# A change to a kernel

A Trainium2 kernel in raw Bass. Each change is traced through the code before it is run; then its result is given, and at the end why.

## The inputs

From the reference program:

~~~python
kernel_name = 'mk_adj_resnorm_d1_adj_r2_140dd7'
~~~

The reference program's inputs, by name, type and shape:

~~~text
x: float32 [32, 256, 256]
adj: float32 [32, 256, 256]
L0_gnn_W1: float32 [512, 256]
L0_gnn_b1: float32 [512]
L0_gnn_gamma: float32 [512]
L0_gnn_beta: float32 [512]
L0_gnn_W2: float32 [256, 512]
L0_gnn_b2: float32 [256]
~~~

## The kernel

This version passes the check below. Parts that the changes do not touch are left out, as marked.

~~~python
import concourse.bass as bass
from concourse import mybir
from contextlib import ExitStack
def hypergraph_kernel(nc, x, adj, w1, b1, gamma, beta, w2, b2, out):
    f32 = mybir.dt.float32
    f32r = mybir.dt.float32r
    bf16 = mybir.dt.bfloat16
    ALU = mybir.AluOpType
    ACT = mybir.ActivationFunctionType
    AX = mybir.AxisListType
    P = nc.NUM_PARTITIONS
    N, C, D = x.shape
    DH = w1.shape[0]
    B = C // P
    HB = DH // P
    EPS = 1e-5
# ... lines 17 to 26 stand in the diff
    ctx = ExitStack()
    with ctx:
        def sb(name, shape, dt=f32):
            return ctx.enter_context(nc.sbuf_tensor(name, shape, dt))
        def ps(name, shape):
            return ctx.enter_context(nc.psum_tensor(name, shape, f32))
        def sem(name):
            return ctx.enter_context(nc.semaphore(name))
        ident = sb("ident", [P, P])
        ident_16 = sb("ident_16", [P, P], bf16)
        w1_nat = sb("w1_nat", [P, HB, D])
# ... lines 38 to 40 left out
        w2t = sb("w2t", [P, HB, D])
        w2g_hi = sb("w2g_hi", [P, HB, D], f32r)
        w2g_lo = sb("w2g_lo", [P, HB, D], f32r)
        gamma_col = sb("gamma_col", [P, HB])
        beta_col = sb("beta_col", [P, HB])
        beta_wide = sb("beta_wide", [P, HB, P])
        ones = sb("ones", [P, P])
        b1_all = sb("b1_all", [P, DH])
        b2_all = sb("b2_all", [P, B, D])
        beta_w2 = sb("beta_w2", [P, B, D])
        row0_nat = sb("row0_nat", [N, C])
        row0_rest = sb("row0_rest", [P, B, 2, N])
        row0_cut = sb("row0_cut", [P, B, N, PARTS], bf16)
        row0_now = sb("row0_now", [P, RING, B, PARTS], bf16)
        minus_half = sb("minus_half", [P, B])
        adj_in = sb("adj_in", [P, RING, B, C])
        x_in = sb("x_in", [P, RING, B, D])
        H = sb("H", [P, RING, B, C], f32r)
        H16 = sb("H16", [P, B, C], bf16)
        HT16 = sb("HT16", [P, B, C], bf16)
        HT = sb("HT", [P, RING, B, C], f32r)
        skip = sb("skip", [P, RING, B, D])
        counts = sb("counts", [P, RING, 2, B])
        recips = sb("recips", [P, RING, 2, B])
        dn = sb("dn", [P, RING, B])
        clamp = sb("clamp", [P, 2, B])
        x_hi = sb("x_hi", [P, B, D], f32r)
        x_lo = sb("x_lo", [P, B, D], f32r)
        m_hi = sb("m_hi", [P, B, D], f32r)
        m_lo = sb("m_lo", [P, B, D], f32r)
# ... lines 71 to 76 left out
        mv_h = sb("mv_h", [P, B, 2])
        var_h = sb("var_h", [P, B])
        rstd_h = sb("rstd_h", [P, B])
        minus_mean_h = sb("minus_mean_h", [P, B])
        t_hi = sb("t_hi", [P, B, HB, P], f32r)
        t_lo = sb("t_lo", [P, B, HB, P], f32r)
        y_sum = sb("y_sum", [P, B, D])
        y_hi = sb("y_hi", [P, B, D], f32r)
# ... lines 85 to 104 stand in the diff
        b1_in = sem("b1_in")
        scales_in = sem("scales_in")
        b2_in = sem("b2_in")
        setup_pool = sem("setup_pool")
        ident_made = sem("ident_made")
        w1_turned = sem("w1_turned")
        w1hi_made = sem("w1hi_made")
        w1lo_made = sem("w1lo_made")
# ... lines 113 to 115 left out
        w2_kept = sem("w2_kept")
        w2hi_made = sem("w2hi_made")
        w2lo_made = sem("w2lo_made")
        beta_spread = sem("beta_spread")
        bias_done = sem("bias_done")
# ... lines 121 to 124 left out
        xhi_made = sem("xhi_made")
        xlo_made = sem("xlo_made")
# ... lines 127 to 157 left out
        ysum_made = sem("ysum_made")
        yhi_made = sem("yhi_made")
        ylo_made = sem("ylo_made")
        p_done = sem("p_done")
        phi_made = sem("phi_made")
        plo_made = sem("plo_made")
        o_done = sem("o_done")
        res_made = sem("res_made")
        bno_made = sem("bno_made")
# ... lines 167 to 173 stand in the diff
            return cut.bitcast(f32)
        block = ctx.enter_context(nc.Block())
        @block.sync
        def _(sp):
            def load(n, r, again):
                if again:
                    sp.wait_ge(h_made, n - RING + 1)
                sp.dma_start(adj_in[:, r], adj_rows[n]).then_inc(adj_loaded[r], 16)
                if again:
                    sp.wait_ge(xhi_made, n - RING + 1)
# ... lines 184 to 192 stand in the diff
            load(1, 1, False)
            sp.dma_start(b1_all[:], b1.partition_broadcast(P)).then_inc(b1_in, 16)
            sp.dma_start(w2_nat[:], w2.rearrange("(b p) h -> p b h", p=P)).then_inc(w2_in, 16)
            sp.dma_start(gamma_col[:], gamma.rearrange("(b p) -> p b", p=P),
                         allow_slow_non_contiguous=True).then_inc(scales_in, 16)
            sp.dma_start(beta_col[:], beta.rearrange("(b p) -> p b", p=P),
                         allow_slow_non_contiguous=True).then_inc(scales_in, 16)
            for b in range(B):
                sp.dma_start(b2_all[:, b], b2.partition_broadcast(P)).then_inc(b2_in, 16)
            for n in range(2, RING):
                load(n, n, False)
# ... lines 204 to 217 stand in the diff
            pool.memset(ones[:], 1.0).then_inc(setup_pool, 1)
            pool.memset(minus_half[:], -0.5).then_inc(setup_pool, 1)
            pool.wait_ge(setup_pool, 3)
            pool.affine_select(out=ident[:], in_=ident[:], compare_op=ALU.not_equal, fill=1.0, base=0,
                               pattern=[[-1, P]], channel_multiplier=1).then_inc(setup_pool, 1)
            def cut_x(n, r, arrived):
                pool.wait_ge(x_loaded[r], arrived)
                pool.wait_ge(xhi_made, n + 1)
                pool.tensor_tensor(x_lo[:], x_in[:, r], read(x_hi[:]), ALU.subtract).then_inc(xlo_made, 1)
            def add_skip(n, r):
                pool.wait_ge(doubled, n + 1)
                pool.tensor_tensor(skip[:, r], skip[:, r], b2_all[:], ALU.add).then_inc(skip_made, 1)
            def cut_y(n):
                pool.wait_ge(yhi_made, n + 1)
                pool.tensor_tensor(y_lo[:], y_sum[:], read(y_hi[:]), ALU.subtract).then_inc(ylo_made, 1)
            def normalise_hidden(n, b):
# ... lines 234 to 237 left out
                pool.tensor_scalar(var_h[:, b:b + 1], mv_h[:, b, 1:2], EPS, None, ALU.add).then_inc(rstdh_steps, 1)
                pool.wait_ge(rstdh_steps, 3 * k + 1)
                pool.tensor_tensor(rstd_h[:, b:b + 1], var_h[:, b:b + 1], minus_half[:, 0:1],
                                   ALU.pow).then_inc(rstdh_steps, 1)
                pool.tensor_scalar(minus_mean_h[:, b:b + 1], mv_h[:, b, 0:1], -1.0, None,
                                   ALU.mult).then_inc(rstdh_steps, 1)
                steps = settled(pool, 3 * k + 3)
                pool.wait_ge(setup_pool, 1)
# ... lines 246 to 277 stand in the diff
                step(i, i, 0, before=i >= 1, three_before=i >= 3)
# ... lines 279 to 286 stand in the diff
                act.wait_ge(x_loaded[r], arrived)
                act.activation(x_hi[:], x_in[:, r], ACT.Copy).then_inc(xhi_made, 1)
            def keep_ht(n, r):
                act.wait_ge(ht_turned, n + 1)
                for b in range(B):
                    act.activation(HT[:, r, b], ht_ps[:, b], ACT.Copy,
                                   accum_out=counts[:, r, 0, b:b + 1]).then_inc(ht_made, 1)
            def pick_row0(n, r):
                act.activation(row0_now[:, r], row0_cut[:, :, n, :], ACT.Copy).then_inc(row0_copied, 1)
            def double(n, r):
                act.activation(skip[:, r], x_in[:, r], ACT.Copy, scale=2.0).then_inc(doubled, 1)
            def copy_h(n, r):
                act.wait_ge(h_made, n + 1)
# ... lines 300 to 311 stand in the diff
                for b in range(B):
                    act.activation(m_hi[:, b], ma_ps[:, b], ACT.Copy,
                                   scale=recips[:, r, 0, b:b + 1]).then_inc(mhi_made, 1)
            def cut_a(n):
                act.wait_ge(a_done, n + 1)
                act.activation(a_hi[:], ma_ps[:], ACT.Copy).then_inc(ahi_made, 1)
            def relu(n, b):
                act.wait_ge(pre_made, B * n + b + 1)
                act.activation(act_h[:, b], pre[:, b], ACT.Relu).then_inc(relu_made, 1)
            def cut_t(n, b):
                act.wait_ge(t_turned, B * n + b + 1)
                act.activation(t_hi[:, b], t_ps[:, b], ACT.Copy).then_inc(thi_made, 1)
# ... lines 324 to 333 stand in the diff
                act.wait_ge(w2_kept, B)
# ... lines 335 to 376 stand in the diff
            for b in range(B):
                act.wait_ge(w1_turned, b + 1)
                act.activation(w1t_hi[:, b], z_ps[:, b], ACT.Copy).then_inc(w1hi_made, 1)
            act.wait_ge(row0_steps, 5)
            pick_row0(0, 0)
            cut_a(0)
            cut_x(1, 1, 16)
            step(0, 0, 0, before=False, two_before=False, three_before=False, setup=True)
            for i in range(1, FIRST):
                step(i, i, 0, two_before=i >= 2, three_before=i >= 3)
# ... lines 387 to 395 stand in the diff
                dve.wait_ge(adj_loaded[r], arrived)
                dve.tensor_scalar(H[:, r], adj_in[:, r], 0.0, None, ALU.not_equal).then_inc(h_made, 1)
            def clamp_counts(n, r):
                dve.wait_ge(ht_made, B * (n + 1))
                dve.tensor_scalar(clamp[:, 0], counts[:, r, 0], TINY, None, ALU.max).then_inc(be_clamped, 1)
            def invert_counts(n, r):
                dve.wait_ge(be_clamped, n + 1)
                dve.reciprocal(recips[:, r, 0], clamp[:, 0]).then_inc(be_made, 1)
            def sum_degrees(n, r):
                dve.wait_ge(deg_done, n + 1)
                dve.tensor_reduce(counts[:, r, 1], ht_ps[:, :, 0:PARTS], AX.X, ALU.add).then_inc(deg_summed, 1)
# ... lines 407 to 409 left out
            def invert_degrees(n, r):
                dve.wait_ge(deg_clamped, n + 1)
                dve.reciprocal(recips[:, r, 1], clamp[:, 1]).then_inc(deg_inverted, 1)
            def node_scale(n, r):
                dve.wait_ge(deg_inverted, n + 1)
                dve.scalar_tensor_tensor(out=dn[:, r], in0=counts[:, r, 1], scalar=0.0, in1=recips[:, r, 1],
                                         op0=ALU.is_gt, op1=ALU.mult).then_inc(dn_made, 1)
            def cut_m(n, r):
                dve.wait_ge(mhi_made, B * (n + 1))
                for b in range(B):
                    dve.scalar_tensor_tensor(out=m_lo[:, b], in0=ma_ps[:, b], scalar=recips[:, r, 0, b:b + 1],
                                             in1=read(m_hi[:, b]), op0=ALU.mult,
                                             op1=ALU.subtract).then_inc(mlo_made, 1)
            def cut_a(n):
                dve.wait_ge(ahi_made, n + 1)
                dve.tensor_tensor(a_lo[:], ma_ps[:], read(a_hi[:]), ALU.subtract).then_inc(alo_made, 1)
            def scale_z(n, r, b):
                dve.wait_ge(dn_made, n + 1)
                dve.wait_ge(z_done, B * n + b + 1)
                dve.scalar_tensor_tensor(out=pre[:, b], in0=z_ps[:, b], scalar=dn[:, r, b:b + 1],
                                         in1=b1_all[:], op0=ALU.mult, op1=ALU.add).then_inc(pre_made, 1)
            def hidden_stats(n, b):
                dve.wait_ge(relu_made, B * n + b + 1)
                dve.bn_stats(bn_h[:, b], act_h[:, b]).then_inc(bnh_made, 1)
            def hidden_moments(n, b):
                k = settled(dve, B * n + b + 1)
                dve.wait_ge(ident_made, 1)
                dve.wait_ge(bnh_made, k)
                dve.bn_aggr(mv_h[:, b], bn_h[:, b]).then_inc(mvh_made, 1)
            def cut_t(n, b):
                dve.wait_ge(thi_made, B * n + b + 1)
                dve.tensor_tensor(t_lo[:, b], t_ps[:, b], read(t_hi[:, b]), ALU.subtract).then_inc(tlo_made, 1)
# ... lines 442 to 480 stand in the diff
                                             in1=read(w2g_hi[:, b]), op0=ALU.mult,
                                             op1=ALU.subtract).then_inc(w2lo_made, 1)
                dve.wait_ge(bias_done, 1)
# ... lines 484 to 550 stand in the diff
            dve.tensor_copy(row0_cut[:, :, :, 1], row0_rest[:, :, 0]).then_inc(row0_steps, 1)
            dve.wait_ge(row0_steps, 3)
            dve.tensor_tensor(row0_rest[:, :, 1], row0_rest[:, :, 0], row0_cut[:, :, :, 1],
# ... lines 554 to 561 stand in the diff
                dve.wait_ge(w1hi_made, b + 1)
                dve.tensor_tensor(w1t_lo[:, b], z_ps[:, b], read(w1t_hi[:, b]), ALU.subtract).then_inc(w1lo_made, 1)
            cut_a(0)
            sum_degrees(0, 0)
# ... lines 566 to 571 stand in the diff
                step(i, i, 0, two_before=i >= 2)
# ... lines 573 to 580 stand in the diff
                for k, (lhs, rhs) in enumerate(pairs):
                    mm = pe.matmul(out, lhs, rhs, start=start and k == 0, stop=stop and k == len(pairs) - 1)
                return mm
            def turn_h(n, r, reused):
                pe.wait_ge(h16_made, n + 1)
                if reused:
                    pe.wait_ge(deg_summed, n)
                for e in range(B):
                    for b in range(B):
                        mm = product(ht_ps[:, e, b * P:(b + 1) * P], [(H16[:, b, e * P:(e + 1) * P], ident_16[:])])
                mm.then_inc(ht_turned, 1)
            def edge_sums(n, r):
                pe.wait_ge(xhi_made, n + 1)
                pe.wait_ge(xlo_made, n + 1)
                for e in range(B):
                    mm = product(ma_ps[:, e], [(H[:, r, b, e * P:(e + 1) * P], part[:, b])
                                               for part in (x_hi, x_lo) for b in range(B)])
                mm.then_inc(m_done, 1)
            def degrees(n, r):
                pe.wait_ge(row0_copied, n + 1)
                pe.wait_ge(ht16_made, n + 1)
                for b in range(B):
                    mm = product(ht_ps[:, b, 0:PARTS], [(HT16[:, e, b * P:(b + 1) * P], row0_now[:, r, e])
                                                        for e in range(B)])
                mm.then_inc(deg_done, 1)
            def node_sums(n, r):
                pe.wait_ge(mhi_made, B * (n + 1))
                pe.wait_ge(mlo_made, B * (n + 1))
                for d in range(B):
                    mm = product(ma_ps[:, d], [(part[:, e, d * P:(d + 1) * P], HT[:, r, e])
                                               for part in (m_hi, m_lo) for e in range(B)])
                mm.then_inc(a_done, 1)
            def hidden(n, reused):
                pe.wait_ge(ahi_made, n + 1)
                pe.wait_ge(alo_made, n + 1)
                for b in range(B):
                    if reused:
                        pe.wait_ge(pre_made, B * n + b - 1)
                    mm = product(z_ps[:, b], [(a[:, d, b * P:(b + 1) * P], w[:, d])
                                              for a, w in ((a_hi, w1t_hi), (a_hi, w1t_lo), (a_lo, w1t_hi))
                                              for d in range(B)])
                    mm.then_inc(z_done, 1)
            def turn_t(n, b):
                pe.wait_ge(norm_made, B * n + b + 1)
                for h in range(HB):
                    mm = pe.transpose(t_ps[:, b, h], norm_h[:, b, h * P:(h + 1) * P], ident[:])
                mm.then_inc(t_turned, 1)
            def project(n):
                for b in range(B):
                    pe.wait_ge(thi_made, B * n + b + 1)
                    product(y_ps[:, b], [(t_hi[:, b, h], w[:, h]) for w in (w2g_hi, w2g_lo) for h in range(HB)],
                            stop=False)
# ... lines 633 to 653 stand in the diff
                for b in range(B):
# ... lines 655 to 690 stand in the diff
            pe.wait_ge(row0_in, 16)
            for b in range(B):
                mm = pe.transpose(y_ps[:, b, 0:N], row0_nat[:, b * P:(b + 1) * P], ident[0:N, 0:N])
            mm.then_inc(row0_turned, 1)
            edge_sums(0, 0)
            pe.wait_ge(w1_in, 16)
            for b in range(B):
                for h in range(HB):
                    mm = pe.transpose(z_ps[:, b, h * P:(h + 1) * P], w1_nat[:, h, b * P:(b + 1) * P], ident[:])
# ... lines 700 to 705 stand in the diff
                step(i, i, two_before=i >= 2)
# ... lines 707 to 714 stand in the diff
    import concourse.bacc as _bacc
    from concourse import mybir as _mybir
    from concourse.bass_utils import run_bass_kernel_spmd as _run
    nc = _bacc.Bacc("TRN2", target_bir_lowering=False, num_devices=1)
    arrays, args = {}, []
    for name in _INS:
        a = _np.ascontiguousarray(inputs[name])
# ... lines 722 to 728 left out
~~~

## The check

Each version is built for the chip and then run in the instruction-level simulator with its race detector on. The run must end, and the outputs must be finite and agree with the reference within bounds. A version can fail by a data race, a semaphore race, a deadlock, NaN or inf, wrong values, a read of memory that it has not written, or a refusal by the build. The simulator fills memory that was never written with NaN and refuses most reads of bytes that still belong to an earlier tile.

## Change 1, to the kernel above

~~~diff
--- before.py
+++ after.py
@@ -17,10 +17,10 @@
     PARTS = 3
     TINY = 1.2e-38
     RING = 4
-    FIRST = 4
-    LOOPS = (N - FIRST) // RING - 1
+    FIRST = 5
+    LOOPS = (N - FIRST) // RING
     LAST = FIRST + RING * LOOPS
-    assert (B, HB) == (2, 4) and N % RING == 0 and LAST == N - RING
+    assert (B, HB) == (2, 4) and N % RING == 0 and LAST == N - 3
     x_rows = x.rearrange("n (p b) d -> n p b d", b=B)
     adj_rows = adj.rearrange("n (p b) e -> n p b e", b=B)
     out_rows = out.rearrange("n (p b) d -> n p b d", b=B)
@@ -85,20 +85,21 @@
         y_lo = sb("y_lo", [P, B, D], f32r)
         p_hi = sb("p_hi", [P, B, D], f32r)
         p_lo = sb("p_lo", [P, B, D], f32r)
-        res = sb("res", [P, B, D])
-        bn_o = sb("bn_o", [P, B, 6])
-        mv_o = sb("mv_o", [P, B, 2])
-        var_o = sb("var_o", [P, B])
-        rstd_o = sb("rstd_o", [P, B])
-        minus_mean_o = sb("minus_mean_o", [P, B])
-        shift_o = sb("shift_o", [P, B])
-        fin = sb("fin", [P, B, D])
+        res = sb("res", [P, 2, B, D])
+        bn_o = sb("bn_o", [P, 2, B, 6])
+        mv_o = sb("mv_o", [P, 2, B, 2])
+        var_o = sb("var_o", [P, 2, B])
+        rstd_o = sb("rstd_o", [P, 2, B])
+        minus_mean_o = sb("minus_mean_o", [P, 2, B])
+        shift_o = sb("shift_o", [P, 2, B])
+        fin = sb("fin", [P, 2, B, D])
         ht_ps = ps("ht_ps", [P, B, C])
         ma_ps = ps("ma_ps", [P, B, C])
         y_ps = ps("y_ps", [P, B, D])
         po_ps = ps("po_ps", [P, B, D])
         z_ps = ps("z_ps", [P, B, DH])
         t_ps = ps("t_ps", [P, B, HB, P])
+        last_po_ps, last_p_hi, last_p_lo = z_ps[:, :, 0:D], x_hi, x_lo
         w1_in = sem("w1_in")
         w2_in = sem("w2_in")
         row0_in = sem("row0_in")
@@ -167,7 +168,7 @@
         mvo_made = sem("mvo_made")
         rstdo_steps = sem("rstdo_steps")
         fin_made = sem("fin_made")
-        stored = sem("stored")
+        stored = [sem("stored_even"), sem("stored_odd")]
         def settled(engine, value):
             return value if isinstance(value, int) else engine.to_reg(value)
         def read(cut):
@@ -184,9 +185,9 @@
                     sp.wait_ge(xlo_made, n - RING + 1)
                     sp.wait_ge(doubled, n - RING + 1)
                 sp.dma_start(x_in[:, r], x_rows[n]).then_inc(x_loaded[r], 16)
-            def store(n):
+            def store(n, q):
                 sp.wait_ge(fin_made, 2 * (n + 1))
-                sp.dma_start(out_rows[n], fin[:]).then_inc(stored, 16)
+                sp.dma_start(out_rows[n], fin[:, q]).then_inc(stored[q], 16)
             load(0, 0, False)
             sp.dma_start(row0_nat[:], adj[:, 0, :]).then_inc(row0_in, 16)
             sp.dma_start(w1_nat[:], w1.rearrange("(b p) d -> p b d", p=P)).then_inc(w1_in, 16)
@@ -204,14 +205,15 @@
             for n in range(RING, 2 * RING):
                 load(n, n - RING, True)
                 if n > RING:
-                    store(n - RING - 1)
+                    store(n - RING - 1, (n - RING - 1) % 2)
             with sp.Fori(2, N // RING) as j:
                 for c in range(RING):
                     load(RING * j + c, c, True)
-                    store(RING * j + c - RING - 1)
+                    store(RING * j + c - RING - 1, (c - 1) % 2)
             for n in range(N - RING - 1, N):
-                store(n)
-            sp.wait_ge(stored, 16 * N)
+                store(n, n % 2)
+            for q in range(2):
+                sp.wait_ge(stored[q], 16 * N // 2)
         @block.gpsimd
         def _(pool):
             pool.memset(ident[:], 0.0).then_inc(setup_pool, 1)
@@ -246,32 +248,29 @@
                 pool.wait_ge(rstdh_steps, steps)
                 pool.tensor_scalar(norm_h[:, b], act_h[:, b], minus_mean_h[:, b:b + 1], rstd_h[:, b:b + 1],
                                    ALU.add, ALU.mult).then_inc(norm_made, 1)
-            def out_scale(n):
+            def out_scale(n, q):
                 made = settled(pool, B * (n + 1))
                 pool.wait_ge(setup_pool, 1)
                 pool.wait_ge(mvo_made, made)
-                pool.tensor_scalar(var_o[:], mv_o[:, :, 1], EPS, None, ALU.add).then_inc(rstdo_steps, 1)
+                pool.tensor_scalar(var_o[:, q], mv_o[:, q, :, 1], EPS, None, ALU.add).then_inc(rstdo_steps, 1)
                 pool.wait_ge(rstdo_steps, 4 * n + 1)
-                pool.tensor_tensor(rstd_o[:], var_o[:], minus_half[:], ALU.pow).then_inc(rstdo_steps, 1)
-                pool.tensor_scalar(minus_mean_o[:], mv_o[:, :, 0], -1.0, None, ALU.mult).then_inc(rstdo_steps, 1)
+                pool.tensor_tensor(rstd_o[:, q], var_o[:, q], minus_half[:], ALU.pow).then_inc(rstdo_steps, 1)
+                pool.tensor_scalar(minus_mean_o[:, q], mv_o[:, q, :, 0], -1.0, None, ALU.mult).then_inc(rstdo_steps, 1)
                 pool.wait_ge(rstdo_steps, 4 * n + 3)
-                pool.tensor_tensor(shift_o[:], minus_mean_o[:], rstd_o[:], ALU.mult).then_inc(rstdo_steps, 1)
-            def step(i, c, j, two_after=True, now=True, before=True, three_before=True):
-                last = isinstance(i, int) and i == N - 1
+                pool.tensor_tensor(shift_o[:, q], minus_mean_o[:, q], rstd_o[:, q], ALU.mult).then_inc(rstdo_steps, 1)
+            def step(i, c, j, two_after=True, after=True, before=True, three_before=True):
                 if three_before:
-                    out_scale(i - 3)
-                if now and not last:
+                    out_scale(i - 3, (c - 3) % 2)
+                if after:
                     add_skip(i, c % RING)
-                if now:
-                    normalise_hidden(i, 0)
-                    normalise_hidden(i, 1)
+                normalise_hidden(i, 0)
+                normalise_hidden(i, 1)
                 if before:
                     cut_y(i - 1)
-                if last:
+                if not after:
                     add_skip(i, c % RING)
                 if two_after:
                     cut_x(i + 2, (c + 2) % RING, 16 * (j + (c + 2) // RING + 1))
-            cut_x(0, 0, 16)
             cut_x(1, 1, 16)
             pool.wait_ge(b2_in, 16 * B)
             for i in range(FIRST):
@@ -279,8 +278,10 @@
             with pool.Fori(0, LOOPS) as j:
                 for c in range(FIRST, FIRST + RING):
                     step(RING * j + c, c, j)
-            for i in range(LAST, N + 3):
-                step(i, i, 0, two_after=i + 2 < N, now=i < N, before=i - 1 < N)
+            for i in range(LAST, N):
+                step(i, i, 0, two_after=i + 2 < N, after=i + 1 < N)
+            for n in range(N - 3, N):
+                out_scale(n, n % 2)
         @block.scalar
         def _(act):
             def cut_x(n, r, arrived):
@@ -300,12 +301,12 @@
                 act.activation(H16[:], read(H[:, r]), ACT.Copy).then_inc(h16_made, 1)
             def copy_ht(n):
                 act.activation(HT16[:], ht_ps[:], ACT.Copy).then_inc(ht16_made, 1)
-            def normalise_out(n, b):
+            def normalise_out(n, q, b, pair):
                 act.wait_ge(rstdo_steps, 4 * (n + 1))
-                if not isinstance(n, int) or n > 0:
-                    act.wait_ge(stored, 16 * n)
-                act.activation(fin[:, b], res[:, b], ACT.Identity, bias=shift_o[:, b:b + 1],
-                               scale=rstd_o[:, b:b + 1]).then_inc(fin_made, 1)
+                if not isinstance(n, int) or n > 1:
+                    act.wait_ge(stored[q], 16 * pair)
+                act.activation(fin[:, q, b], res[:, q, b], ACT.Identity, bias=shift_o[:, q, b:b + 1],
+                               scale=rstd_o[:, q, b:b + 1]).then_inc(fin_made, 1)
             def cut_m(n, r):
                 act.wait_ge(be_made, n + 1)
                 act.wait_ge(m_done, n + 1)
@@ -324,10 +325,10 @@
             def cut_y(n):
                 act.wait_ge(ysum_made, n + 1)
                 act.activation(y_hi[:], y_sum[:], ACT.Copy).then_inc(yhi_made, 1)
-            def cut_p(n, r):
+            def cut_p(n, r, p, hi):
                 act.wait_ge(p_done, n + 1)
                 for b in range(B):
-                    act.activation(p_hi[:, b], po_ps[:, b], ACT.Copy,
+                    act.activation(hi[:, b], p[:, b], ACT.Copy,
                                    scale=recips[:, r, 0, b:b + 1]).then_inc(phi_made, 1)
             def cut_w2():
                 act.wait_ge(scales_in, 32)
@@ -335,42 +336,39 @@
                 for b in range(HB):
                     act.activation(w2g_hi[:, b], w2t[:, b], ACT.Copy,
                                    scale=gamma_col[:, b:b + 1]).then_inc(w2hi_made, 1)
-            def step(i, c, j, two_after=True, after=True, now=True, before=True, two_before=True,
-                     three_before=True, setup=False):
-                if now:
-                    double(i, c % RING)
-                if after:
-                    copy_h(i + 1, (c + 1) % RING)
-                if now:
-                    relu(i, 0)
-                if after:
-                    keep_ht(i + 1, (c + 1) % RING)
-                if now:
-                    relu(i, 1)
-                if after:
-                    cut_m(i + 1, (c + 1) % RING)
-                if two_before:
-                    cut_p(i - 2, (c - 2) % RING)
-                if after:
-                    pick_row0(i + 1, (c + 1) % RING)
+            def step(i, c, j, two_after=True, after=True, before=True, two_before=True, three_before=True,
+                     setup=False):
+                this, behind, ahead, far = c % RING, (c - 2) % RING, (c + 1) % RING, (c + 2) % RING
+                double(i, this)
+                if after:
+                    copy_h(i + 1, ahead)
+                relu(i, 0)
+                if after:
+                    keep_ht(i + 1, ahead)
+                relu(i, 1)
+                if after:
+                    cut_m(i + 1, ahead)
+                if two_before:
+                    cut_p(i - 2, behind, po_ps, p_hi)
+                if after:
+                    pick_row0(i + 1, ahead)
                     copy_ht(i + 1)
                 if three_before:
-                    normalise_out(i - 3, 0)
+                    normalise_out(i - 3, (c - 3) % 2, 0, RING // 2 * j + (c - 3) // 2)
                 if after:
                     cut_a(i + 1)
                 if setup:
                     cut_w2()
                 if three_before:
-                    normalise_out(i - 3, 1)
+                    normalise_out(i - 3, (c - 3) % 2, 1, RING // 2 * j + (c - 3) // 2)
                 if before:
                     cut_y(i - 1)
-                if now:
-                    cut_t(i, 0)
-                    cut_t(i, 1)
+                cut_t(i, 0)
+                cut_t(i, 1)
                 if two_after:
-                    cut_x(i + 2, (c + 2) % RING, 16 * (j + (c + 2) // RING + 1))
+                    cut_x(i + 2, far, 16 * (j + (c + 2) // RING + 1))
+            copy_h(0, 0)
             cut_x(0, 0, 16)
-            copy_h(0, 0)
             keep_ht(0, 0)
             copy_ht(0)
             cut_m(0, 0)
@@ -387,9 +385,17 @@
             with act.Fori(0, LOOPS) as j:
                 for c in range(FIRST, FIRST + RING):
                     step(RING * j + c, c, j)
-            for i in range(LAST, N + 3):
-                step(i, i, 0, two_after=i + 2 < N, after=i + 1 < N, now=i < N, before=i - 1 < N,
-                     two_before=i - 2 < N)
+            for i in range(LAST, N):
+                step(i, i, 0, two_after=i + 2 < N, after=i + 1 < N)
+            act.wait_ge(p_done, N - 1)
+            cut_y(N - 1)
+            cut_p(N - 2, (N - 2) % RING, po_ps, p_hi)
+            for b in range(B):
+                normalise_out(N - 3, (N - 3) % 2, b, (N - 3) // 2)
+            cut_p(N - 1, (N - 1) % RING, last_po_ps, last_p_hi)
+            for n in range(N - 2, N):
+                for b in range(B):
+                    normalise_out(n, n % 2, b, n // 2)
         @block.vector
         def _(dve):
             def make_h(n, r, arrived):
@@ -442,39 +448,39 @@
             def add_bias(n):
                 dve.wait_ge(y_done, n + 1)
                 dve.tensor_tensor(y_sum[:], y_ps[:], beta_w2[:], ALU.add).then_inc(ysum_made, 1)
-            def cut_p(n, r):
+            def cut_p(n, r, p, hi, lo):
                 dve.wait_ge(phi_made, B * (n + 1))
                 for b in range(B):
-                    dve.scalar_tensor_tensor(out=p_lo[:, b], in0=po_ps[:, b], scalar=recips[:, r, 0, b:b + 1],
-                                             in1=read(p_hi[:, b]), op0=ALU.mult,
+                    dve.scalar_tensor_tensor(out=lo[:, b], in0=p[:, b], scalar=recips[:, r, 0, b:b + 1],
+                                             in1=read(hi[:, b]), op0=ALU.mult,
                                              op1=ALU.subtract).then_inc(plo_made, 1)
-            def add_up(n, r, b, reused):
+            def add_up(n, r, q, b, o):
                 if b == 0:
                     dve.wait_ge(o_done, n + 1)
                     dve.wait_ge(skip_made, n + 1)
-                    if reused:
-                        dve.wait_ge(fin_made, B * n)
-                dve.scalar_tensor_tensor(out=res[:, b], in0=po_ps[:, b], scalar=dn[:, r, b:b + 1],
+                    if not isinstance(n, int) or n > 1:
+                        dve.wait_ge(fin_made, B * (n - 1))
+                dve.scalar_tensor_tensor(out=res[:, q, b], in0=o[:, b], scalar=dn[:, r, b:b + 1],
                                          in1=skip[:, r, b], op0=ALU.mult, op1=ALU.add).then_inc(res_made, 1)
-            def out_stats(n, b):
+            def out_stats(n, q, b):
                 dve.wait_ge(res_made, B * n + b + 1)
-                dve.bn_stats(bn_o[:, b], res[:, b]).then_inc(bno_made, 1)
-            def out_moments(n):
+                dve.bn_stats(bn_o[:, q, b], res[:, q, b]).then_inc(bno_made, 1)
+            def out_moments(n, q):
                 k = settled(dve, B * (n + 1))
                 dve.wait_ge(ident_made, 1)
                 dve.wait_ge(bno_made, k)
                 for b in range(B):
-                    dve.bn_aggr(mv_o[:, b], bn_o[:, b]).then_inc(mvo_made, 1)
+                    dve.bn_aggr(mv_o[:, q, b], bn_o[:, q, b]).then_inc(mvo_made, 1)
             def keep_w2():
                 for b in range(B):
                     dve.wait_ge(w2_turned, b + 1)
                     dve.tensor_copy(w2t[:, :, b * P:(b + 1) * P], t_ps[:, b]).then_inc(w2_kept, 1)
-            def cut_w2_and_bias():
+            def spread_beta():
                 dve.wait_ge(scales_in, 32)
                 for b in range(HB):
                     dve.tensor_scalar(beta_wide[:, b], ones[:], beta_col[:, b:b + 1], None,
                                       ALU.mult).then_inc(beta_spread, 1)
-                dve.wait_ge(w2_kept, B)
+            def cut_w2_and_bias():
                 for b in range(HB):
                     dve.wait_ge(w2hi_made, b + 1)
                     dve.scalar_tensor_tensor(out=w2g_lo[:, b], in0=w2t[:, b], scalar=gamma_col[:, b:b + 1],
@@ -484,67 +490,68 @@
                 for b in range(B):
                     dve.tensor_copy(beta_w2[:, b], y_ps[:, 0]).then_inc(bias_kept, 1)
                 dve.wait_ge(bias_kept, B)
-            def step(i, c, j, two_after=True, after=True, now=True, before=True, two_before=True, setup=False):
-                last = isinstance(i, int) and i == N - 1
-                this, behind, ahead, far = c % RING, (c - 2) % RING, (c + 1) % RING, (c + 2) % RING
-                if now:
-                    scale_z(i, this, 0)
+            def step(i, c, j, two_after=True, after=True, before=True, two_before=True, setup=False):
+                this, behind, ahead, far, q = c % RING, (c - 2) % RING, (c + 1) % RING, (c + 2) % RING, c % 2
+                scale_z(i, this, 0)
+                if setup:
+                    spread_beta()
                 if before:
                     cut_t(i - 1, 0)
-                if now:
-                    scale_z(i, this, 1)
-                    hidden_stats(i, 0)
-                if before and not last:
+                scale_z(i, this, 1)
+                hidden_stats(i, 0)
+                if before and after:
                     cut_t(i - 1, 1)
                 if after:
                     clamp_counts(i + 1, ahead)
-                if now:
-                    hidden_moments(i, 0)
+                hidden_moments(i, 0)
                 if after:
                     invert_counts(i + 1, ahead)
-                if now:
-                    hidden_stats(i, 1)
+                hidden_stats(i, 1)
                 if after:
                     cut_m(i + 1, ahead)
-                if now:
-                    hidden_moments(i, 1)
-                if last:
+                hidden_moments(i, 1)
+                if not after:
                     cut_t(i - 1, 1)
                 if two_before:
-                    cut_p(i - 2, behind)
-                if setup:
-                    keep_w2()
+                    cut_p(i - 2, behind, po_ps, p_hi, p_lo)
                 if before:
                     add_bias(i - 1)
                 if after:
                     cut_a(i + 1)
                     sum_degrees(i + 1, ahead)
                 if two_before:
-                    add_up(i - 2, behind, 0, not isinstance(i, int) or i > 2)
+                    add_up(i - 2, behind, q, 0, po_ps)
                 if after:
                     clamp_degrees(i + 1, ahead)
                 if two_before:
-                    add_up(i - 2, behind, 1, True)
+                    add_up(i - 2, behind, q, 1, po_ps)
                 if after:
                     invert_degrees(i + 1, ahead)
-                if two_before:
-                    out_stats(i - 2, 0)
+                else:
+                    cut_t(i, 0)
+                    cut_t(i, 1)
+                if two_before:
+                    out_stats(i - 2, q, 0)
                 if after:
                     node_scale(i + 1, ahead)
                 if setup:
                     cut_w2_and_bias()
                 if two_before:
-                    out_stats(i - 2, 1)
+                    out_stats(i - 2, q, 1)
                 if two_after:
                     make_h(i + 2, far, 16 * (j + (c + 2) // RING + 1))
                 if two_before:
-                    out_moments(i - 2)
+                    out_moments(i - 2, q)
             dve.wait_ge(setup_pool, 4)
             dve.tensor_copy(ident_16[:], ident[:]).then_inc(ident_made, 1)
             make_h(0, 0, 16)
+            dve.wait_ge(xhi_made, 1)
+            dve.tensor_tensor(x_lo[:], x_in[:, 0], read(x_hi[:]), ALU.subtract).then_inc(xlo_made, 1)
+            clamp_counts(0, 0)
             dve.wait_ge(row0_turned, 1)
             turned = y_ps[:, :, 0:N]
             dve.tensor_copy(row0_cut[:, :, :, 0], turned).then_inc(row0_steps, 1)
+            invert_counts(0, 0)
             dve.wait_ge(row0_steps, 1)
             dve.tensor_tensor(row0_rest[:, :, 0], turned, row0_cut[:, :, :, 0], ALU.subtract).then_inc(row0_steps, 1)
             dve.wait_ge(row0_steps, 2)
@@ -554,8 +561,6 @@
                               ALU.subtract).then_inc(row0_steps, 1)
             dve.wait_ge(row0_steps, 4)
             dve.tensor_copy(row0_cut[:, :, :, 2], row0_rest[:, :, 1]).then_inc(row0_steps, 1)
-            clamp_counts(0, 0)
-            invert_counts(0, 0)
             cut_m(0, 0)
             make_h(1, 1, 16)
             for b in range(B):
@@ -566,6 +571,7 @@
             clamp_degrees(0, 0)
             invert_degrees(0, 0)
             node_scale(0, 0)
+            keep_w2()
             dve.wait_ge(b1_in, 16)
             step(0, 0, 0, before=False, two_before=False, setup=True)
             for i in range(1, FIRST):
@@ -573,8 +579,20 @@
             with dve.Fori(0, LOOPS) as j:
                 for c in range(FIRST, FIRST + RING):
                     step(RING * j + c, c, j)
-            for i in range(LAST, N + 2):
-                step(i, i, 0, two_after=i + 2 < N, after=i + 1 < N, now=i < N, before=i - 1 < N)
+            for i in range(LAST, N):
+                step(i, i, 0, two_after=i + 2 < N, after=i + 1 < N)
+            dve.wait_ge(ylo_made, N - 1)
+            add_bias(N - 1)
+            dve.wait_ge(yhi_made, N)
+            dve.tensor_tensor(y_lo[:], y_sum[:], read(y_hi[:]), ALU.subtract).then_inc(ylo_made, 1)
+            cut_p(N - 2, (N - 2) % RING, po_ps, p_hi, p_lo)
+            cut_p(N - 1, (N - 1) % RING, last_po_ps, last_p_hi, last_p_lo)
+            for n, o in ((N - 2, po_ps), (N - 1, last_po_ps)):
+                for b in range(B):
+                    add_up(n, n % RING, n % 2, b, o)
+                for b in range(B):
+                    out_stats(n, n % 2, b)
+                out_moments(n, n % 2)
         @block.tensor
         def _(pe):
             def product(out, pairs, start=True, stop=True):
@@ -633,21 +651,21 @@
                     pe.wait_ge(tlo_made, B * n + b + 1)
                     mm = product(y_ps[:, b], [(t_lo[:, b, h], w2g_hi[:, h]) for h in range(HB)], start=False)
                 mm.then_inc(y_done, 1)
-            def edge_sums_2(n, r, reused):
+            def edge_sums_2(n, r, p, reused):
                 pe.wait_ge(yhi_made, n + 1)
                 pe.wait_ge(ylo_made, n + 1)
                 if reused:
                     pe.wait_ge(res_made, B * n)
                 for e in range(B):
-                    mm = product(po_ps[:, e], [(H[:, r, b, e * P:(e + 1) * P], part[:, b])
-                                               for part in (y_hi, y_lo) for b in range(B)])
+                    mm = product(p[:, e], [(H[:, r, b, e * P:(e + 1) * P], part[:, b])
+                                           for part in (y_hi, y_lo) for b in range(B)])
                 mm.then_inc(p_done, 1)
-            def node_sums_2(n, r):
+            def node_sums_2(n, r, o, hi, lo):
                 pe.wait_ge(phi_made, B * (n + 1))
                 pe.wait_ge(plo_made, B * (n + 1))
                 for b in range(B):
-                    mm = product(po_ps[:, b], [(HT[:, r, e, b * P:(b + 1) * P], part[:, e])
-                                               for part in (p_hi, p_lo) for e in range(B)])
+                    mm = product(o[:, b], [(HT[:, r, e, b * P:(b + 1) * P], part[:, e])
+                                           for part in (hi, lo) for e in range(B)])
                 mm.then_inc(o_done, 1)
             def turn_w2():
                 pe.wait_ge(w2_in, 16)
@@ -655,36 +673,32 @@
                     for h in range(HB):
                         mm = pe.transpose(t_ps[:, b, h], w2_nat[:, b, h * P:(h + 1) * P], ident[:])
                     mm.then_inc(w2_turned, 1)
-            def step(i, c, after=True, now=True, before=True, two_before=True, setup=False):
+            def step(i, c, after=True, before=True, two_before=True, setup=False):
                 peeled = isinstance(i, int)
-                if now:
-                    hidden(i, not peeled or i > 0)
-                if two_before:
-                    edge_sums_2(i - 2, (c - 2) % RING, not peeled or i > 2)
-                if after:
-                    turn_h(i + 1, (c + 1) % RING, True)
-                    edge_sums(i + 1, (c + 1) % RING)
+                behind, ahead = (c - 2) % RING, (c + 1) % RING
+                hidden(i, not peeled or i > 0)
+                if two_before:
+                    edge_sums_2(i - 2, behind, po_ps, not peeled or i > 2)
+                if after:
+                    turn_h(i + 1, ahead, True)
+                    edge_sums(i + 1, ahead)
                 if setup:
-                    turn_w2()
+                    pe.wait_ge(w2_kept, B)
+                    pe.wait_ge(beta_spread, HB)
+                    product(y_ps[:, 0], [(beta_wide[:, h], w2t[:, h]) for h in range(HB)]).then_inc(bias_done, 1)
                 if before:
                     if peeled and i == 1:
                         pe.wait_ge(w2lo_made, HB)
                         pe.wait_ge(bias_kept, B)
                     project(i - 1)
                 if after:
-                    node_sums(i + 1, (c + 1) % RING)
-                if two_before:
-                    node_sums_2(i - 2, (c - 2) % RING)
-                if after:
-                    degrees(i + 1, (c + 1) % RING)
-                if setup:
-                    pe.wait_ge(w2_kept, B)
-                if now:
-                    turn_t(i, 0)
-                    turn_t(i, 1)
-                if setup:
-                    pe.wait_ge(beta_spread, HB)
-                    product(y_ps[:, 0], [(beta_wide[:, h], w2t[:, h]) for h in range(HB)]).then_inc(bias_done, 1)
+                    node_sums(i + 1, ahead)
+                if two_before:
+                    node_sums_2(i - 2, behind, po_ps, p_hi, p_lo)
+                if after:
+                    degrees(i + 1, ahead)
+                turn_t(i, 0)
+                turn_t(i, 1)
             pe.wait_ge(setup_pool, 4)
             pe.wait_ge(ident_made, 1)
             turn_h(0, 0, False)
@@ -700,6 +714,7 @@
                 mm.then_inc(w1_turned, 1)
             node_sums(0, 0)
             degrees(0, 0)
+            turn_w2()
             pe.wait_ge(w1lo_made, B)
             step(0, 0, before=False, two_before=False, setup=True)
             for i in range(1, FIRST):
@@ -707,8 +722,14 @@
             with pe.Fori(0, LOOPS) as j:
                 for c in range(FIRST, FIRST + RING):
                     step(RING * j + c, c)
-            for i in range(LAST, N + 2):
-                step(i, i, after=i + 1 < N, now=i < N, before=i - 1 < N)
+            for i in range(LAST, N):
+                step(i, i, after=i + 1 < N)
+            pe.wait_ge(ysum_made, N - 1)
+            project(N - 1)
+            edge_sums_2(N - 2, (N - 2) % RING, po_ps, True)
+            edge_sums_2(N - 1, (N - 1) % RING, last_po_ps, False)
+            node_sums_2(N - 2, (N - 2) % RING, po_ps, p_hi, p_lo)
+            node_sums_2(N - 1, (N - 1) % RING, last_po_ps, last_p_hi, last_p_lo)
 _INS = ["x", "adj", "L0_gnn_W1", "L0_gnn_b1", "L0_gnn_gamma", "L0_gnn_beta", "L0_gnn_W2", "L0_gnn_b2"]
 def kernel(**inputs):
     import numpy as _np
~~~

### Trace

1. Diff, in order.
 - FIRST 4→5, LOOPS and the assert: trip bounds.
 - `res`, `bn_o`, `mv_o`, `var_o`, `rstd_o`, `minus_mean_o`, `shift_o`, `fin` gain a parity axis of 2. `last_po_ps` aliases `z_ps[:, :, 0:D]`; `last_p_hi`/`last_p_lo` alias `x_hi`/`x_lo`.
 - `stored` becomes two semaphores; `store(n, q)`.
 - Pool: `cut_x(0)` dropped, `out_scale(n, q)`, new tail.
 - ACT: `normalise_out` takes q and pair, `cut_p` takes its buffers, `copy_h(0)` moves before `cut_x(0)`, new tail.
 - DVE: `cut_p`/`add_up`/`out_stats`/`out_moments` parameterised; `keep_w2` before step 0; `spread_beta` split off; x_lo of sample 0 made here; `cut_t(i)` in the last step; new tail with y_lo.
 - PE: `turn_w2` before step 0, bias product earlier, new tail using z_ps.

2. Bounds. With N = 4m, LOOPS = (4m-5)//4 = m-2 and LAST = 5+4m-8 = N-3, so the assert holds. The loop covers 5..N-4, the tail N-3..N-1. `16 * (j + (c + 2) // RING + 1)` at c=5, j=0 gives sample 7: 16*(0+1+1)=32, the second load of slot 3. At c=8, sample 10: 16*3=48, third load of slot 2. Both are right.

3. `stored`. Is the wait for `fin[:, q]` reuse counted correctly? `normalise_out(n)` waits `stored[q] >= 16 * pair`, pair = n//2. n=2: 16, which is store 0. Loop c=5, j=0: n=2, `2*0 + (5-3)//2` = 1; c=8, j=1: n=9, 2+2=4, stores 1,3,5,7. Parity `(c - 3) % 2` equals n's, since 4j is even. SP's `(c - 1) % 2` for n = 4j+c-5 agrees too (c=0 is odd). Could two stores share one semaphore in flight? `store(n+2)` waits `fin_made`, whose `normalise_out(n+2)` waited for store n in full, so no partial increments mix. Final wait 16*N//2 equals N/2 stores of 16.

4. `res` reuse. `add_up(n)` writes `res[:, q]`, last read by `normalise_out(n-2)`; `fin_made >= B*(n-1)` counts samples 0..n-2. The guard `n > 1` exempts just 0 and 1, which are first uses. The same wait covers `mv_o[:, q]`, since ACT waited `rstdo_steps, 4*(n-1)`, after Pool's reads. `rstd_o`/`shift_o` of n follow `mvo_made` of n, hence `normalise_out(n-2)`. Pool's own order is kept by `rstdo_steps` 4n+1 and 4n+3. `q = c % 2` is the parity of i-2. These hold.

5. x_lo of sample 0 now comes from DVE and later ones from Pool: can `xlo_made` be met by the wrong increment, or the write collide? Pool's `cut_x(1, 1, 16)` waits `xhi_made >= 2`. ACT's second `x_hi` follows `cut_a(0)`, which waits a_done 1, and PE reached that after `edge_sums(0)` waited `xlo_made >= 1`. So DVE's increment precedes Pool's, and PE has finished with x_lo. DVE's read of `x_in[:, 0]` follows `xhi_made`, after ACT's load wait.

6. Start-up cycles. ACT: `copy_h(0,0)` needs h_made, which DVE gives before it waits `xhi_made`. Then x_hi, x_lo. `clamp_counts(0, 0)` needs ht_made 2: PE `turn_h(0)` and ACT `keep_ht(0)`, neither behind DVE's later work. `row0_turned` follows on PE without DVE. `invert_counts` feeds ACT `cut_m(0)`, then DVE `cut_m(0,0)`. ACT's wait for `row0_steps, 5` is met before. No cycle.

7. w2. PE `turn_w2()` after `degrees(0, 0)`, DVE `keep_w2()` after `sum_degrees(0)`; w2_in's load waits on nothing. PE then waits `w2_kept` and `beta_spread` in step 0, before `node_sums(1)`. `spread_beta()` sits after `scale_z(0, 0)`, needing only `hidden(0)`, already issued. Does the product overwrite y_ps while row 0 is read? DVE's reads of `turned` precede `keep_w2`, and PE waited w2_kept. Does `turn_t(0)` overwrite t_ps early? The same wait stands ahead of it. The removed DVE wait on w2_kept is covered by `w2hi_made`, since ACT waits `w2_kept, B`. `scales_in` is waited for in `spread_beta`, earlier on DVE. `project(0)` waits `bias_kept`.

8. Last DVE step, i = N-1. `cut_t(N-1)` waits thi_made 2N. ACT reaches it after `normalise_out(N-4)` and `cut_y(N-2)`: the first needs `out_moments(N-4)` from DVE step N-2, the second `add_bias(N-2)`, which DVE issued already. PE `turn_t(N-1)` follows `node_sums_2(N-3)`, whose p_hi and p_lo are made before. Overwriting t_lo: `add_bias(N-2)` waited y_done N-1, so `project(N-2)` is through. No deadlock.

9. Tail, y path. PE waits `ysum_made, N-1`, so y_ps is free, and projects N-1 with tlo 2N present. DVE's `ylo_made >= N-1` means Pool's `cut_y(N-2)` is done with y_sum, and that followed ACT's read through yhi_made. `add_bias(N-1)` is safe. ACT's `p_done, N-1` means `edge_sums_2(N-2)` has read y_hi and y_lo before `cut_y(N-1)` rewrites y_hi; DVE's y_lo follows `yhi_made, N`. The N-th ylo increment is DVE's, ordered after all of Pool's.

10. Aliases. `edge_sums_2(N-1, ..., last_po_ps, False)` writes both z banks without a res wait. Last reader: DVE `scale_z(N-1, 1)`; PE waits `ylo_made, N`, incremented by DVE later in its stream than pre. Could banks collide? The Trainium skill's PSUM page says two engines on one bank and quadrant raise a collision. ACT's `cut_p(N-1)` waits p_done N; DVE's waits phi_made 2N; PE's `node_sums_2(N-1)` waits plo 2N; DVE's `add_up` waits o_done N. All strictly in turn. Each output slice is 256 fp32 in one bank, with its own `start`.
 x_hi as last_p_hi: `edge_sums(N-1)` and Pool's `cut_x(N-1)` both precede p_done N (PE waited xlo N). x_lo written after phi_made likewise. Both are f32r `[P, B, D]`, as p_hi was.

11. Tail, rest. `edge_sums_2(N-2)` waits res_made 2(N-2), supplied by `add_up(N-3)` in step N-1. ACT's `normalise_out(N-3)` needs Pool's `out_scale(N-3)`, fed by DVE step N-1. `add_up(N-1)` waits fin_made 2(N-2), just that normalisation. Pool's skip N-1 comes in its step N-1. SP stores in order. p_hi rewritten by `cut_p(N-2)` follows p_done N-1, behind `node_sums_2(N-3)` on PE, whose matmuls, per the Trainium skill's tensor engine page, complete in order. SBUF growth is about 4 KiB per partition; small.

12. Weighing: no fault was met. The riskiest new access is the matmul into z_ps as `last_po_ps` without a reuse wait, closed by `pe.wait_ge(ylo_made, n + 1)` with n = N-1, since DVE makes that increment. Next is the split of x_lo and y_lo between two engines, closed by `xhi_made` 2 and `ylo_made` N-1. The version should pass.

Verdict before the run: it passes the check (chance of passing: 88 in 100).

### Result

The version passed the check.

## Why change 1 passed

A near version failed with a semaphore race:

~~~text
SemaphoreRace: Activation (I-1238) waits for semaphore $174 stored >= 432, which can be met by SP (I-192) (incremented it to 432) and also by SP (I-196) (incremented it to 448): on hardware the wait may pass after either.
~~~

From that version to this one (the hunks that bear on the fault; one other is left out):

~~~diff
--- before.py
+++ after.py
@@ -169,5 +169,5 @@
         rstdo_steps = sem("rstdo_steps")
         fin_made = sem("fin_made")
-        stored = sem("stored")
+        stored = [sem("stored_even"), sem("stored_odd")]
         def settled(engine, value):
             return value if isinstance(value, int) else engine.to_reg(value)
@@ -188,5 +188,5 @@
             def store(n, q):
                 sp.wait_ge(fin_made, 2 * (n + 1))
-                sp.dma_start(out_rows[n], fin[:, q]).then_inc(stored, 16)
+                sp.dma_start(out_rows[n], fin[:, q]).then_inc(stored[q], 16)
             load(0, 0, False)
             sp.dma_start(row0_nat[:], adj[:, 0, :]).then_inc(row0_in, 16)
@@ -213,5 +213,6 @@
             for n in range(N - RING - 1, N):
                 store(n, n % 2)
-            sp.wait_ge(stored, 16 * N)
+            for q in range(2):
+                sp.wait_ge(stored[q], 16 * N // 2)
         @block.gpsimd
         def _(pool):
@@ -301,8 +302,8 @@
             def copy_ht(n):
                 act.activation(HT16[:], ht_ps[:], ACT.Copy).then_inc(ht16_made, 1)
-            def normalise_out(n, q, b):
+            def normalise_out(n, q, b, pair):
                 act.wait_ge(rstdo_steps, 4 * (n + 1))
                 if not isinstance(n, int) or n > 1:
-                    act.wait_ge(stored, 16 * (n - 1))
+                    act.wait_ge(stored[q], 16 * pair)
                 act.activation(fin[:, q, b], res[:, q, b], ACT.Identity, bias=shift_o[:, q, b:b + 1],
                                scale=rstd_o[:, q, b:b + 1]).then_inc(fin_made, 1)
@@ -354,5 +355,5 @@
                     copy_ht(i + 1)
                 if three_before:
-                    normalise_out(i - 3, (c - 3) % 2, 0)
+                    normalise_out(i - 3, (c - 3) % 2, 0, RING // 2 * j + (c - 3) // 2)
                 if after:
                     cut_a(i + 1)
@@ -360,5 +361,5 @@
                     cut_w2()
                 if three_before:
-                    normalise_out(i - 3, (c - 3) % 2, 1)
+                    normalise_out(i - 3, (c - 3) % 2, 1, RING // 2 * j + (c - 3) // 2)
                 if before:
                     cut_y(i - 1)
@@ -391,9 +392,9 @@
             cut_p(N - 2, (N - 2) % RING, po_ps, p_hi)
             for b in range(B):
-                normalise_out(N - 3, (N - 3) % 2, b)
+                normalise_out(N - 3, (N - 3) % 2, b, (N - 3) // 2)
             cut_p(N - 1, (N - 1) % RING, last_po_ps, last_p_hi)
             for n in range(N - 2, N):
                 for b in range(B):
-                    normalise_out(n, n % 2, b)
+                    normalise_out(n, n % 2, b, n // 2)
         @block.vector
         def _(dve):
~~~

The easiest place to break is reuse of `fin[:, q]`. `normalise_out(n)` overwrites the half that store n-2 reads, while store n-1 may still be running.

The near version had one `stored` and waited `16 * (n - 1)`. The message's 432 is 16·27, so n = 28. Store 26 brings the count to 432 and store 27 to 448. Store 27 needs only `fin_made` 56, which follows `normalise_out(27)`; that one had waited for 416, stores 0 to 25. Both stores can therefore be in flight on one counter.

The Trainium skill's DMA page gives the rule: a DMA's 16 increments come from engines that finish independently, so another DMA's early increments can fill the count. Its remedy is one semaphore per in-flight slot. The message applies the same rule.

Here `stored = [sem("stored_even"), sem("stored_odd")]` and `act.wait_ge(stored[q], 16 * pair)` give each half its own counter. Store n+2 follows `normalise_out(n+2)`, which waited for store n in full, so one store at most is in flight per semaphore. The older kernel was safe with one semaphore because it waited `16 * n`: all earlier stores had landed before `fin` was rewritten.

On a chip. No chip run of this version is shown, and a pass in the simulator leaves that open.

The trace in hindsight. The forecast was right. Step 3 decided it: it asked whether store n and store n+2 share a semaphore in flight, and its counts hold on recounting (n = 2 gives 16; c = 8, j = 1 gives n = 9 and pair 4).

Step 6's "`row0_turned` follows on PE without DVE" is false. PE first waits `ident_made`, then `h16_made` through `turn_h(0, 0, False)`; both rest on DVE. Those DVE instructions stand before its `clamp_counts(0, 0)`, so the conclusion of no cycle survives.

Step 12 ranked the z_ps alias first, though the near failure lay in step 3's `stored`. The pass settles, in the simulator, the tail's aliases and the two engines that write x_lo and y_lo. No step rested on left-out lines.

To carry over. When a store buffer is doubled and the reuse wait is loosened to the store before last, check that each increment the wait does not count is ordered after the wait or after the increments it counts: one semaphore per slot, with the wait counted in that slot's stores, gave that order here.
